# A change to a kernel

A Trainium2 kernel in raw Bass. Each change is traced through the code before it is run; then its result is given, and at the end why.

## The inputs

From the reference program:

~~~python
kernel_name = 'mk_gnn_resnorm_d1_gnn_r8_1e75c5'
_drawn_inputs = setup_inputs
def setup_inputs(seed: int=0):
    np.random.seed(seed)
    _w = jnp.asarray
    def _rec_inputs():
        import jax
        import jax.numpy as jnp
        _gk = jax.random.key(seed)
        x = -0.000202 + 1 * jax.random.normal(jax.random.fold_in(_gk, 1), (6250, 128), jnp.float32)
        _s = jax.random.randint(jax.random.fold_in(_gk, 2), (50000,), 0, 6250, jnp.int32)
        _d = jax.random.randint(jax.random.fold_in(_gk, 3), (50000,), 0, 6250, jnp.int32)
        _loop = jnp.arange(6250, dtype=jnp.int32)
        src = jnp.concatenate([_s, _d, _loop])
        dst = jnp.concatenate([_d, _s, _loop])
        _o = jnp.argsort(dst, stable=True)
        src = src[_o]
        dst = dst[_o]
        edge_attr_128 = -4.21973e-05 + 0.999841 * jax.random.normal(jax.random.fold_in(_gk, 11), (106250, 128), jnp.float32)
        return (x, src, dst, edge_attr_128)
    x, src, dst, edge_attr_128 = _rec_inputs()
    def _L0_gnn_setup():
        import jax, jax.numpy as jnp
        import numpy as np
        N_NODES = 6250
        N_EDGES = 75000
        F = 128
        LOG2 = np.float32(np.log(2.0))
        def shifted_softplus(x):
            return jax.nn.softplus(x) - LOG2
        key = jax.random.key(seed)
        k1, k2, k3, k4, k5 = jax.random.split(key, 5)
        nodes = jax.random.normal(k1, (N_NODES, F), dtype=jnp.float32)
        edges = jax.random.normal(k2, (N_EDGES, F), dtype=jnp.float32)
        edge_index = jax.random.randint(k3, (2, N_EDGES), 0, N_NODES, dtype=jnp.int32)
        W1 = jax.random.normal(k4, (F, F), dtype=jnp.float32) * np.float32(1.0 / np.sqrt(F))
        W2 = jax.random.normal(k5, (F, F), dtype=jnp.float32) * np.float32(1.0 / np.sqrt(F))
        b1 = jnp.zeros((F,), dtype=jnp.float32)
        b2 = jnp.zeros((F,), dtype=jnp.float32)
        return {'nodes': nodes, 'edges': edges, 'edge_index': edge_index, 'W1': W1, 'b1': b1, 'W2': W2, 'b2': b2}
    _L0_gnn_all = _L0_gnn_setup()
    _L0_gnn_in = {k: v for k, v in _L0_gnn_all.items() if k in ('W1', 'b1', 'W2', 'b2')}
    del _L0_gnn_all
    return {'x': x, 'src': src, 'dst': dst, 'edge_attr_128': edge_attr_128, 'L0_gnn_W1': _L0_gnn_in['W1'], 'L0_gnn_b1': _L0_gnn_in['b1'], 'L0_gnn_W2': _L0_gnn_in['W2'], 'L0_gnn_b2': _L0_gnn_in['b2']}
def setup_inputs(seed=0):
    import zlib
    import numpy as np
    out = dict(_drawn_inputs(seed))
    spreads = {'L0_gnn_b1': (0.0, 0.1), 'L0_gnn_b2': (0.0, 0.1)}
    factors = {}
    for name, (base, spread) in spreads.items():
        noise = np.random.default_rng([zlib.crc32(name.encode()), seed]).standard_normal(out[name].shape)
        drawn = base * np.exp(spread * noise) if base else spread * noise
        out[name] = jnp.asarray(drawn.astype(out[name].dtype))
    for name, factor in factors.items():
        out[name] = (out[name] * factor).astype(out[name].dtype)
    return out
~~~

## The kernel

This version passes the check below. Parts that the changes do not touch are left out, as marked.

~~~python
import math
from contextlib import ExitStack
from itertools import groupby
import numpy as np
import concourse.bass as bass
from concourse import mybir
P = 128
TILES = 4
GROUP = P * TILES
DEPTH = 4
ROUND = 4
COLS = ROUND * TILES
LN2 = math.log(2.0)
EPS = 1e-5
SPLITS = 3
BLOCKS = 49
KINDS = BLOCKS + 1
WIDTH = P + 4
CHUNKS = (52, 52, 52, 28, 24)
SIGMAS = 5.5
DRIFT = 60
FILL_ROWS = 12
REGIONS = 4
HOTS = 3
FINAL = 4
def gnn_program(nc, x, src, dst, edge, w1, b1, w2, b2, out):
    fp32, bf16 = mybir.dt.float32, mybir.dt.bfloat16
    i32, u16 = mybir.dt.int32, mybir.dt.uint16
    ALU, ACT, AX = mybir.AluOpType, mybir.ActivationFunctionType, mybir.AxisListType
    nodes, feat = x.shape
    edges = edge.shape[0]
    assert feat == P and -(-nodes // P) == BLOCKS
    groups = -(-edges // GROUP)
    whole = edges // GROUP
    assert groups == whole + 1 and sum(CHUNKS) == groups
    last_start = edges - GROUP
    repeated = whole * GROUP - last_start
    max_base = nodes - P
    late_groups = groups - P
    tail = nodes - P * (BLOCKS - 1)
    rounds = groups // ROUND
    chunk_n = len(CHUNKS)
    max_cols = max(CHUNKS) * TILES
    max_rounds = max(CHUNKS) // ROUND
    def first_group(c):
        return sum(CHUNKS[:c])
    def chunk_of(g):
        return next(c for c in range(chunk_n) if g < first_group(c + 1))
    def loops(c, b, margin):
        n0, n1 = (first_group(h) * GROUP * nodes / edges for h in (c, c + 1))
        low = max(b * P, n0 - margin if c else 0)
        return max(0, min((b + 1) * P, nodes, n1 + margin) - low)
    def share(c, b):
        n = CHUNKS[c] * GROUP - (repeated if c == chunk_n - 1 else 0)
        return n * (edges - nodes) / edges * min(P, nodes - b * P) / nodes
    def tiles_of(c, b):
        if b == BLOCKS:
            return 2 if c == chunk_n - 1 else 0
        mean = share(c, 0)
        most = mean + SIGMAS * math.sqrt(mean) + loops(c, min(b, BLOCKS - 2), DRIFT)
        return math.ceil(most / P)
    def cap(c, b):
        return P * tiles_of(c, b)
    def least(c, b):
        mean = share(c, b)
        low = max(0, mean - SIGMAS * math.sqrt(mean) + loops(c, b, -DRIFT))
        return cap(c, b) - math.ceil((cap(c, b) - low) / FILL_ROWS) * FILL_ROWS
    def extra(c):
        n = [tiles_of(c, b) for b in range(BLOCKS)]
        more = [b for b in range(BLOCKS) if n[b] > min(n)]
        assert max(n) == min(n) + 1 and more == list(range(more[0], more[0] + len(more)))
        return min(n), more[0], len(more)
    def chunk_row(c):
        return sum(cap(h, b) for h in range(c) for b in range(KINDS))
    def block_row(c, b):
        return chunk_row(c) + sum(cap(c, a) for a in range(b))
    sorted_rows = chunk_row(chunk_n) + max(CHUNKS) * GROUP
    max_k = max(tiles_of(c, b) for c in range(chunk_n) for b in range(BLOCKS))
    ctx = ExitStack()
    with ctx:
        def sb(name, shape, dtype):
            return ctx.enter_context(nc.sbuf_tensor(name, shape, dtype))
        def bank(name):
            return ctx.enter_context(nc.psum_tensor(name, [P, GROUP], fp32))
        def sem(name):
            return ctx.enter_context(nc.semaphore(name))
        def sems(name, n):
            return [sem(f"{name}{k}") for k in range(n)]
        messages = nc.dram_tensor("messages", (sorted_rows, WIDTH), fp32, kind="Internal").ap()
        dst_ids = nc.dram_tensor("dst_ids", (groups, GROUP), u16, kind="Internal").ap()
        src_ids = nc.dram_tensor("src_ids", (groups, GROUP), u16, kind="Internal").ap()
        spare = -(-(BLOCKS * P + 1 + P - nodes) // FILL_ROWS)
        table_rows = nodes + spare * FILL_ROWS
        table = nc.dram_tensor("table", (table_rows, feat), fp32, kind="Internal").ap()
        ident = sb("ident", [P, P], fp32)
        lower = sb("lower", [P, P], fp32)
        strict = sb("strict", [P, P], bf16)
        ones = sb("ones", [P, P], bf16)
        ones_f = sb("ones_f", [P, P], fp32)
        one = sb("one", [P, 1], fp32)
        eps = sb("eps", [P, 1], fp32)
        lane = sb("lane", [P, 1], fp32)
        lane_row = sb("lane_row", [P, P], fp32)
        zeros = sb("zeros", [P, FILL_ROWS * WIDTH], fp32)
        w1_sb = sb("w1_sb", [P, P], fp32)
        w2_sb = sb("w2_sb", [P, P], fp32)
        b1_col = sb("b1_col", [P, 1], fp32)
        b1_neg = sb("b1_neg", [P, 1], fp32)
        b1_rows = sb("b1_rows", [P, P], fp32)
        b2_bc = sb("b2_bc", [P, P], fp32)
        b2_part = sb("b2_part", [P, SPLITS, P], bf16)
        b2_rest = sb("b2_rest", [P, SPLITS, P], fp32)
        b2_sum = sb("b2_sum", [P, 2, P], bf16)
        b2_rows = sb("b2_rows", [P, TILES, P], bf16)
        id_n = (P, late_groups)
        id_in = [sb(f"id_in{k}", [n, 2, GROUP], i32) for k, n in enumerate(id_n)]
        id_out = [sb(f"id_out{k}", [n, GROUP], u16) for k, n in enumerate(id_n)]
        src_f = [sb(f"src_f{k}", [n, GROUP], fp32) for k, n in enumerate(id_n)]
        repeated_ids = sb("repeated_ids", [1, repeated], i32)
        lo = sb("lo", [P, 2], fp32)
        hi = sb("hi", [P, 2], fp32)
        base_f = sb("base_f", [P, 2], fp32)
        base_diag = sb("base_diag", [P, groups], fp32)
        span = sb("span", [P, 2], fp32)
        outside = sb("outside", [P, 2], fp32)
        outside_any = sb("outside_any", [P, 1], fp32)
        base_row = sb("base_row", [1, groups], i32)
        window_node = sb("window_node", [P, groups], fp32)
        over = sb("over", [1, chunk_n, 2 * BLOCKS], fp32)
        most_row = sb("most_row", [1, chunk_n, BLOCKS], fp32)
        least_row = sb("least_row", [1, chunk_n, BLOCKS], fp32)
        over_any = sb("over_any", [1, 1], fp32)
        flag = sb("flag", [1, 1], i32)
        node_i = sb("node_i", [P, groups * TILES], i32)
        block_of = sb("block_of", [P, groups * TILES], bf16)
        lane_of = sb("lane_of", [P, groups * TILES], fp32)
        kind_hot = sb("kind_hot", [P, 2, KINDS * max_cols], bf16)
        by8 = sb("by8", [P, KINDS * max_rounds, 8], bf16)
        counts = sb("counts", [P, 2, max_rounds, KINDS], bf16)
        counts_so_far = sb("counts_so_far", [P, 2, max_rounds, KINDS], bf16)
        equal = sb("equal", [P, 2, max_rounds, COLS], bf16)
        earlier = sb("earlier", [P, max_rounds, COLS], bf16)
        offset = sb("offset", [P, 2, max_cols], fp32)
        chosen = sb("chosen", [P, COLS, KINDS], fp32)
        rank_sum = sb("rank_sum", [P, 2, COLS], fp32)
        row_idx = sb("row_idx", [P, groups * TILES], i32)
        edge_sb = sb("edge_sb", [P, DEPTH, TILES, feat], fp32)
        edge_t = sb("edge_t", [P, 2, GROUP], fp32)
        id_rows = sb("id_rows", [P, DEPTH, GROUP], u16)
        window_x = sb("window_x", [P, DEPTH, feat], fp32)
        window_rest = sb("window_rest", [P, DEPTH, feat], fp32)
        window_low = sb("window_low", [P, DEPTH, feat], bf16)
        onehot = sb("onehot", [P, 2, GROUP], bf16)
        softlog = sb("softlog", [P, 2, GROUP], fp32)
        soft = sb("soft", [P, 2, GROUP], fp32)
        x_dst = sb("x_dst", [P, 2, GROUP], fp32)
        msg = sb("msg", [P, DEPTH, TILES, WIDTH], fp32)
        region = sb("region", [P, REGIONS, max_k, WIDTH], fp32)
        hot = sb("hot", [P, HOTS, max_k, P], fp32)
        y_sb = sb("y_sb", [P, BLOCKS, feat], fp32)
        stats = sb("stats", [P, BLOCKS, 6], fp32)
        mean_var = sb("mean_var", [P, BLOCKS, 2], fp32)
        std = sb("std", [P, BLOCKS], fp32)
        rstd = sb("rstd", [P, BLOCKS], fp32)
        shift = sb("shift", [P, BLOCKS], fp32)
        id_cols = sb("id_cols", [P, 2, TILES], u16)
        dst_idx = sb("dst_idx", [P, TILES], i32)
        src_col = sb("src_col", [P, TILES], fp32)
        trash_col = sb("trash_col", [P, 1], fp32)
        n_same = sb("n_same", [P, TILES], fp32)
        to_trash = sb("to_trash", [P, TILES], fp32)
        add_idx = sb("add_idx", [P, TILES], i32)
        ps_t = bank("ps_t")
        ps_h = [bank(f"ps_h{k}") for k in range(2)]
        ps_w = [bank(f"ps_w{k}") for k in range(2)]
        ps_x = bank("ps_x")
        ps_y = bank("ps_y")
        ps_r = bank("ps_r")
        dst_in = sems("dst_in", 2)
        src_in = sems("src_in", 2)
        weights_in = sem("weights_in")
        x_in = sem("x_in")
        pool_const = sem("pool_const")
        zeros_set = sem("zeros_set")
        padding_set = sem("padding_set")
        repeated_set = sem("repeated_set")
        dve_const = sem("dve_const")
        prep = sem("prep")
        ids_ready = sem("ids_ready")
        ids_saved = sem("ids_saved")
        src_ready = sem("src_ready")
        src_turned = sem("src_turned")
        diag_ready = sem("diag_ready")
        base_sum = sem("base_sum")
        base_ready = sem("base_ready")
        nodes_ready = sem("nodes_ready")
        outside_ready = sem("outside_ready")
        outside_sum = sem("outside_sum")
        b1_ready = sem("b1_ready")
        b2_shift = sem("b2_shift")
        b2_ready = sem("b2_ready")
        lanes_ready = sem("lanes_ready")
        prefilled = sems("prefilled", chunk_n)
        chunk_ready = sem("chunk_ready")
        rank_ready = sem("rank_ready")
        rank_taken = sem("rank_taken")
        rank_summed = sem("rank_summed")
        row_idx_ready = sem("row_idx_ready")
        edge_in = sems("edge_in", DEPTH)
        rows_in = sems("rows_in", DEPTH)
        window_in = sems("window_in", DEPTH)
        transposed = sem("transposed")
        edge_t_ready = sem("edge_t_ready")
        h_ready = sem("h_ready")
        abs_done = sem("abs_done")
        exp_done = sem("exp_done")
        log_ready = sem("log_ready")
        soft_ready = sem("soft_ready")
        onehot_ready = sem("onehot_ready")
# ... lines 220 to 279 left out
        for c in range(chunk_n - 1):
            begin = first_group(c + 1) + 7
            stretch = CHUNKS[c + 1] - (4 if c == chunk_n - 2 else 0)
            item_step += [begin + b * stretch // BLOCKS for b in range(BLOCKS)]
        items_at = {s: [i for i in range(loop_items) if item_step[i] == s]
                    for s in range(steps + 8)}
        last_step = max(steps, max(item_step) + 2)
        def slot(g):
            return g % DEPTH, g // DEPTH
        def scattered_by(g):
            return [16 * TILES * ((g - b) // DEPTH + 1) for b in range(DEPTH)]
        def columns(c):
            return slice(first_group(c) * TILES, first_group(c + 1) * TILES)
        def hot_view(c):
            n = CHUNKS[c] * TILES
            return kind_hot[:, c % 2, 0:KINDS * n]
        def out_views(b0, n):
            return out[b0 * P:(b0 + n) * P, :].rearrange("(b l) f -> l b f", l=P)
        def fills(c):
            found = []
            for (low, high), same in groupby(range(BLOCKS), lambda b: (least(c, b), cap(c, b))):
                same = list(same)
                n, times = len(same), (high - low) // FILL_ROWS
                place = messages[block_row(c, same[0]):block_row(c, same[-1] + 1), :].rearrange(
                    "(b r) w -> b r w", b=n)[:, low:high, :]
                found.append((place.rearrange("b (m r) w -> b m (r w)", r=FILL_ROWS),
                              zeros[0:n, :].unsqueeze(1).broadcast_to([n, times, FILL_ROWS * WIDTH])))
            return found
        def region_view(i):
            c, b = items[i]
            return messages[block_row(c, b):block_row(c, b + 1), :].rearrange("(p k) w -> p (k w)", p=P)
        def last_bank(i):
            return (ps_y, ps_t, ps_h[0], ps_h[1])[(i - loop_items) % 4]
        def counted_at(c):
            return first_group(c) // ROUND + 2
        def ranks_until(r):
            return r + sum(counted_at(c) < r for c in range(chunk_n))
        PIECES = 8
        piece_at = {}
        for c in range(chunk_n - 1):
            every = max(1, (CHUNKS[c] - 12) // PIECES)
            for j in range(PIECES):
                piece_at[first_group(c) + 4 + j * every] = (c + 1, j)
# ... lines 323 to 345 left out
            def load_edges(g):
                b, rnd = slot(g)
                if g >= DEPTH:
                    sp.wait_ge(transposed, g - DEPTH + 1)
                start = last_start if g == whole else g * GROUP
                sp.dma_start(edge_sb[:, b, :, :].rearrange("p q f -> p (q f)"),
                             edge[start:start + GROUP, :].rearrange("(p q) f -> p (q f)", q=TILES)
                             ).then_inc(edge_in[b], 16)
            def load_rows(g):
                b, rnd = slot(g)
                if g >= DEPTH:
                    sp.wait_ge(onehot_ready, g - DEPTH + 1)
                if g in (0, P):
                    sp.wait_ge(ids_saved, 16 * (g // P + 1))
                sp.dma_start(id_rows[:, b, :],
                             dst_ids[g:g + 1, :].broadcast_to([P, GROUP])).then_inc(rows_in[b], 16)
            def load_window(g):
                b, rnd = slot(g)
                if g in (0, P):
                    sp.wait_ge(base_ready, g // P + 1)
                base = sp.value_load(base_row[0:1, g:g + 1], min_val=0, max_val=max_base)
                if g >= DEPTH:
                    sp.wait_ge(x_summed, g - DEPTH + 1)
                sp.dma_start(window_x[:, b, :], x[bass.ds(base, P), :]).then_inc(window_in[b], 16)
            def load_region(i):
                c, b = items[i]
                if b == 0:
                    for d, n in enumerate(scattered_by(first_group(c + 1) - 1)):
                        sp.wait_ge(scattered[d], n)
                if i >= REGIONS:
                    sp.wait_ge(y_summed, i - REGIONS + 1)
                sp.dma_start(region[:, i % REGIONS, 0:tiles_of(c, b), :].rearrange("p k w -> p (k w)"),
                             region_view(i)).then_inc(region_in[i % REGIONS], 16)
# ... lines 379 to 515 left out
            def general_path():
                pool.drain().then_inc(g_arrived, 1)
                pool.wait_ge(g_arrived, 5)
                pool.wait_ge(g_table_set, 32)
                general(0)
                with pool.Fori(1, whole) as g:
                    general(g)
                general(whole)
# ... lines 524 to 532 left out
            def save_dst(k):
                n = id_n[k]
                act.wait_ge(dst_in[k], (16, 48)[k])
                nc.scalar.activation(id_out[k][:, :], id_in[k][:, 0, :], ACT.Copy
                                     ).then_inc(ids_ready, 1)
                act.wait_ge(ids_ready, k + 1)
                act.dma_start(dst_ids[k * P:k * P + n, :], id_out[k][:, :]).then_inc(ids_saved, 16)
            def convert_src(k):
                act.wait_ge(src_in[k], (16, 64)[k])
                nc.scalar.activation(src_f[k][:, :], id_in[k][:, 1, :], ACT.Copy
                                     ).then_inc(src_ready, 1)
            save_dst(0)
            convert_src(0)
            def copy_edge_t(g):
                act.wait_ge(transposed, g + 1)
                if g >= 2:
                    act.wait_ge(h_ready, g - 1)
                nc.scalar.activation(edge_t[:, g % 2, :], ps_t[:, :], ACT.Copy).then_inc(edge_t_ready, 1)
# ... lines 551 to 563 left out
            def copy_x_dst(g):
                act.wait_ge(x_summed, g + 1)
                if g >= 2:
                    act.wait_ge(msg_ready, g - 1)
                nc.scalar.activation(x_dst[:, g % 2, :], ps_x[:, :], ACT.Copy).then_inc(x_dst_ready, 1)
            def put_lanes(g):
                b, rnd = slot(g)
                if g == 0:
                    act.wait_ge(lanes_ready, 1)
                if g == P:
                    act.wait_ge(lanes_ready, 2)
                if g >= DEPTH:
                    act.wait_ge(scattered[b], 16 * TILES * rnd)
                nc.scalar.activation(msg[:, b, :, P:P + 1],
                                     lane_of[:, g * TILES:(g + 1) * TILES].unsqueeze(2), ACT.Copy
                                     ).then_inc(lane_put, 1)
# ... lines 580 to 601 left out
            def general(g):
                act.wait_ge(g_transposed, g + 1)
                nc.scalar.activation(edge_t[:, 0, :], ps_t[:, :], ACT.Copy).then_inc(g_edge_t, 1)
                act.wait_ge(g_h, g + 1)
                part = softlog[:, 0, :]
                nc.scalar.activation(part, ps_h[0][:, :], ACT.Abs, bias=b1_col[:, 0:1]).then_inc(g_abs, 1)
                act.wait_ge(g_abs, g + 1)
                nc.scalar.activation(part, part, ACT.Exp, scale=-1.0).then_inc(g_exp, 1)
                act.wait_ge(g_exp, g + 1)
                nc.scalar.activation(part, part, ACT.Ln, bias=one[:, 0:1]).then_inc(g_log, 1)
                act.wait_ge(g_comb, g + 1)
                nc.scalar.activation(soft[:, 1, :], ps_x[:, :], ACT.Copy).then_inc(g_summed, 1)
# ... lines 614 to 635 left out
        def _(dve):
            done = [0]
            def then(ins):
                done[0] += 1
                ins.then_inc(prep, 1)
                dve.wait_ge(prep, done[0])
# ... lines 642 to 674 left out
            def find_outside():
                then(nc.vector.tensor_tensor(span[:, :], hi[:, :], base_f[:, :], ALU.subtract))
                then(nc.vector.tensor_scalar(outside[:, :], span[:, :], float(P - 1), None, ALU.is_gt))
                nc.vector.tensor_reduce(outside_any[:, :], outside[:, :], AX.X, ALU.max
                                        ).then_inc(outside_ready, 1)
# ... lines 680 to 692 left out
            def prepare(c, j):
                n = CHUNKS[c] * TILES
                r = n // COLS
                hots, kinds = hot_view(c), block_of[:, columns(c)]
# ... lines 697 to 739 left out
            def choose(r):
                c = chunk_of(r * ROUND)
                k = r - first_group(c) // ROUND
                dve.wait_ge(rank_ready, ranks_until(r) + 1)
                hots = hot_view(c).rearrange("p (b n) -> p n b", b=KINDS)[:, k * COLS:(k + 1) * COLS, :]
                nc.vector.tensor_tensor(
                    chosen[:, :, :], ps_r[:, 0:KINDS].unsqueeze(1).broadcast_to([P, COLS, KINDS]),
                    hots, ALU.mult).then_inc(rank_taken, 1)
            def sum_chosen(r):
                c = chunk_of(r * ROUND)
                dve.wait_ge(rank_taken, ranks_until(r) + 1)
                nc.vector.tensor_reduce(rank_sum[:, r % 2, :], chosen[:, :, :], AX.X, ALU.add
                                        ).then_inc(rank_summed, 1)
            def place(r):
                c = chunk_of(r * ROUND)
                k = r - first_group(c) // ROUND
                dve.wait_ge(rank_summed, r + 1)
                nc.vector.scalar_tensor_tensor(
                    row_idx[:, r * COLS:(r + 1) * COLS], rank_sum[:, r % 2, :], float(chunk_row(c)),
                    offset[:, c % 2, k * COLS:(k + 1) * COLS], ALU.add, ALU.add
                ).then_inc(row_idx_ready, 1)
            def check_counts(c):
                dve.wait_ge(rank_ready, ranks_until(counted_at(c)) + 2)
                total = ps_r[0:1, 0:BLOCKS]
                then(nc.vector.tensor_tensor(over[:, c, 0:BLOCKS], total, most_row[:, c, :], ALU.is_gt))
                nc.vector.tensor_tensor(over[:, c, BLOCKS:2 * BLOCKS], total, least_row[:, c, :],
                                        ALU.is_lt).then_inc(rank_taken, 1)
# ... lines 767 to 788 left out
            def split_rest(g):
                b, rnd = slot(g)
                dve.wait_ge(window_in[b], 16 * (rnd + 1))
                if g >= DEPTH:
                    dve.wait_ge(x_summed, g - DEPTH + 1)
                top = window_x[:, b, :].bitcast(bf16)[:, 1::2]
                nc.vector.tensor_tensor(window_rest[:, b, :], window_x[:, b, :], top, ALU.subtract
                                        ).then_inc(rest_ready, 1)
            def split_low(g):
                b, rnd = slot(g)
                dve.wait_ge(rest_ready, g + 1)
                middle = window_rest[:, b, :].bitcast(bf16)[:, 1::2]
                nc.vector.tensor_tensor(window_low[:, b, :], window_rest[:, b, :], middle, ALU.subtract
                                        ).then_inc(low_ready, 1)
            def make_onehot(g):
                b, rnd = slot(g)
                dve.wait_ge(rows_in[b], 16 * (rnd + 1))
                if g >= 2:
                    dve.wait_ge(x_summed, g - 1)
                nc.vector.tensor_scalar(onehot[:, g % 2, :], id_rows[:, b, :], window_node[:, g:g + 1],
                                        None, ALU.is_equal).then_inc(onehot_ready, 1)
            def softplus(g):
                dve.wait_ge(log_ready, g + 1)
                if g >= 2:
                    dve.wait_ge(w_ready, g - 1)
                nc.vector.scalar_tensor_tensor(soft[:, g % 2, :], ps_h[g % 2][:, :], b1_neg[:, 0:1],
                                               softlog[:, g % 2, :], ALU.max, ALU.add
                                               ).then_inc(soft_ready, 1)
            def multiply(g):
                b, rnd = slot(g)
                dve.wait_ge(w_ready, g + 1)
                dve.wait_ge(x_dst_ready, g + 1)
                if g >= DEPTH:
                    dve.wait_ge(scattered[b], 16 * TILES * rnd)
                nc.vector.tensor_tensor(msg[:, b, :, 0:P],
                                        ps_w[g % 2][:, :].rearrange("p (q f) -> p q f", q=TILES),
                                        x_dst[:, g % 2, :].rearrange("p (q f) -> p q f", q=TILES),
                                        ALU.mult).then_inc(msg_ready, 1)
            def make_hot(i):
                c, b = items[i]
                dve.wait_ge(region_in[i % REGIONS], 16 * (i // REGIONS + 1))
                if i >= HOTS:
                    dve.wait_ge(y_summed, i - HOTS + 1)
                for k in range(tiles_of(c, b)):
                    last = nc.vector.tensor_scalar(hot[:, i % HOTS, k, :], lane_row[:, :],
                                                   region[:, i % REGIONS, k, P:P + 1], None, ALU.is_equal)
                last.then_inc(hot_ready, 1)
            def add_y(mine, sums):
                c, b = items[mine[0]]
                if mine[0] == 0:
                    dve.wait_ge(x_in, 32)
                if c:
                    dve.wait_ge(y_added, mine[-1] + 1 - BLOCKS)
                dve.wait_ge(y_summed, mine[-1] + 1)
                rows = y_sb[:, b:b + len(mine), :].rearrange("p b f -> p (b f)")
                nc.vector.tensor_tensor(rows, sums[:, 0:len(mine) * feat], rows, ALU.add
                                        ).then_inc(y_added, len(mine))
# ... lines 846 to 882 left out
            def aggregate(b0):
                n = min(FINAL, BLOCKS - b0)
                dve.wait_ge(stats_ready, b0 + n)
                for b in range(b0, b0 + n):
                    nc.vector.bn_aggr(mean_var[:, b, :], stats[:, b, :]).then_inc(mean_var_ready, 1)
            def scales(b0):
                n = min(FINAL, BLOCKS - b0)
                dve.wait_ge(std_ready, b0 + n)
                nc.vector.reciprocal(rstd[:, b0:b0 + n], std[:, b0:b0 + n]).then_inc(rstd_ready, n)
                dve.wait_ge(rstd_ready, b0 + n)
                nc.vector.scalar_tensor_tensor(shift[:, b0:b0 + n], mean_var[:, b0:b0 + n, 0], -1.0,
                                               rstd[:, b0:b0 + n], ALU.mult, ALU.mult
                                               ).then_inc(shift_ready, n)
# ... lines 896 to 963 left out
        def _(pe):
            def sum_base(k):
                n, g0 = id_n[k], k * P
                pe.wait_ge(diag_ready, k + 1)
                into = (ps_x, ps_y)[k]
                nc.tensor.matmul(into[:, 0:n], ones_f[0:n, :], base_diag[0:n, g0:g0 + n],
                                 start=True, stop=True).then_inc(base_sum, 1)
            def turn_src(k):
                n = id_n[k]
                into = (ps_w[0], ps_y)[k]
                pe.wait_ge(src_ready, k + 1)
                if k == 1:
                    pe.wait_ge(nodes_ready, 2)
                for q in range(TILES):
                    last = nc.tensor.transpose(into[:, q * P:q * P + n], src_f[k][:, q::TILES],
                                               ident[0:n, 0:n])
                last.then_inc(src_turned, 1)
            def transpose(g):
                b, rnd = slot(g)
                pe.wait_ge(edge_in[b], 16 * (rnd + 1))
                if g >= 1:
                    pe.wait_ge(edge_t_ready, g)
                for q in range(TILES):
                    last = nc.tensor.transpose(ps_t[:, q * P:(q + 1) * P], edge_sb[:, b, q, :],
                                               ident[:, :])
                last.then_inc(transposed, 1)
            def layer1(g):
                pe.wait_ge(edge_t_ready, g + 1)
                if g >= 2:
                    pe.wait_ge(soft_ready, g - 1)
                nc.tensor.matmul(ps_h[g % 2][:, :], w1_sb[:, :], edge_t[:, g % 2, :],
                                 start=True, stop=True).then_inc(h_ready, 1)
# ... lines 996 to 1022 left out
            def rank(r):
                c = chunk_of(r * ROUND)
                k = r - first_group(c) // ROUND
                if k == 0:
                    pe.wait_ge(chunk_ready, c + 1)
                if r:
                    pe.wait_ge(rank_taken, ranks_until(r))
                nc.tensor.matmul(ps_r[:, 0:KINDS], strict[:, :], counts[:, c % 2, k, :],
                                 start=True, stop=False)
                nc.tensor.matmul(ps_r[:, 0:KINDS], ones[:, :], counts_so_far[:, c % 2, k, :],
                                 start=False, stop=True).then_inc(rank_ready, 1)
            def count_chunk(c):
                k = CHUNKS[c] // ROUND - 1
                pe.wait_ge(rank_taken, ranks_until(counted_at(c)) + 1)
                nc.tensor.matmul(ps_r[:, 0:KINDS], ones[:, :], counts[:, c % 2, k, :],
                                 start=True, stop=False)
                nc.tensor.matmul(ps_r[:, 0:KINDS], ones[:, :], counts_so_far[:, c % 2, k, :],
                                 start=False, stop=True).then_inc(rank_ready, 1)
            def sum_block(i, into):
                c, b = items[i]
                pe.wait_ge(hot_ready, i + 1)
                last_k = tiles_of(c, b) - 1
                for k in range(last_k + 1):
                    last = nc.tensor.matmul(into, hot[:, i % HOTS, k, :],
                                            region[:, i % REGIONS, k, 0:feat],
                                            start=(k == 0), stop=(k == last_k))
                last.then_inc(y_summed, 1)
            def sum_blocks(mine):
                if mine and mine[0]:
                    pe.wait_ge(y_added, mine[0])
                for n, i in enumerate(mine):
                    sum_block(i, ps_y[:, n * feat:(n + 1) * feat])
            def sum_last(i):
                if i == loop_items:
                    pe.wait_ge(edge_t_ready, groups)
                    pe.wait_ge(soft_ready, groups)
                pe.wait_ge(y_added, max(loop_items, i - 3))
                sum_block(i, last_bank(i)[:, 0:feat])
# ... lines 1061 to 1117 left out
            def general_path():
                pe.drain().then_inc(g_arrived, 1)
                pe.wait_ge(g_arrived, 5)
                general(0)
                with pe.Fori(1, whole) as g:
                    general(g)
                general(whole)
# ... lines 1125 to 1127 left out
_INPUTS = ["x", "src", "dst", "edge_attr_128", "L0_gnn_W1", "L0_gnn_b1", "L0_gnn_W2", "L0_gnn_b2"]
def kernel(**inputs):
# ... lines 1130 to 1133 left out
    for name in _INPUTS:
        a = np.ascontiguousarray(inputs[name])
        arrays[f"in_{name}"] = a
        views.append(nc.dram_tensor(f"in_{name}", a.shape, mybir.dt.from_np(a.dtype),
                                    kind="ExternalInput").ap())
    shape = np.asarray(inputs["x"]).shape
    views.append(nc.dram_tensor("out", shape, mybir.dt.float32, kind="ExternalOutput").ap())
# ... lines 1141 to 1143 left out
~~~

## The check

Each version is built for the chip and then run in the instruction-level simulator with its race detector on. The run must end, and the outputs must be finite and agree with the reference within bounds. A version can fail by a data race, a semaphore race, a deadlock, NaN or inf, wrong values, a read of memory that it has not written, or a refusal by the build. The simulator fills memory that was never written with NaN and refuses most reads of bytes that still belong to an earlier tile.

## Change 1, to the kernel above

~~~diff
--- before.py
+++ after.py
@@ -16,7 +16,7 @@
 BLOCKS = 49
 KINDS = BLOCKS + 1
 WIDTH = P + 4
-CHUNKS = (52, 52, 52, 28, 24)
+CHUNKS = (40, 40, 40, 40, 28, 20)
 SIGMAS = 5.5
 DRIFT = 60
 FILL_ROWS = 12
~~~

### Trace

1. The diff has one hunk: `CHUNKS` goes from (52, 52, 52, 28, 24) to (40, 40, 40, 40, 28, 20). It alters `chunk_n` (5 to 6), `max_cols` (208 to 160), `max_rounds` (13 to 10), `tiles_of`, `cap`, `least`, `max_k`, DRAM rows, the `prefilled` semaphores, `counted_at`, `piece_at`, `item_step` and `loop_items`.

2. Sizes. `groups` = ceil(106250/512) = 208, and 4·40+28+20 = 208, so the first assert holds. Every chunk is a multiple of `ROUND` = 4, giving 10, 10, 10, 10, 7 and 5 rounds. `counted_at` needs a third round, and 5 rounds supply it.

3. Does `extra` assert? For 40 groups, `share` = 20480·0.9412·0.02048 = 394.8, and 5.5 sigma is 109.3, sum 504.0: 4 tiles. A full 128 loops gives 632.0: 5 tiles. Partial blocks need more than 7.96 loops. Chunk 1 covers nodes 1144.7 to 2469.4, so block 8 has 7.3 (4 tiles) and block 19 has 37 (5 tiles). The run is contiguous.
Chunk 4: 276.3+91.4 = 367.8 (3 tiles), 495.8 (4 tiles). Chunk 5: `repeated` = 246, n = 9994, share 192.6+76.3 = 269.0 (3 tiles), 397.0 (4 tiles). Blocks 44 to 48 are raised, contiguous, through `min(b, BLOCKS - 2)`. The assert holds.

4. Do fills go out of range? Chunk 5 block 48: low = 90.1+60.5 = 150.6, cap 512, least = 512−372 = 140. Chunk 0 plain blocks: least = 284. All are nonnegative and lie a multiple of 12 below cap. The repeated block still has 256 rows for 246 entries.

5. Space. `max_k` falls from 6 to 5, and `kind_hot`, `by8` and `counts` shrink. Of the SBUF tensors, only `over`, `most_row` and `least_row` grow, by 784 bytes together. No concern.

6. Preparation pieces. `every` is (40−12)//8 = 3, so pieces for chunk 1 run at groups 4 to 25; for chunk 5 at 164 to 178 with `every` = 2. Each ends before its chunk begins, and `c % 2` alternates as the two buffers need. The body of `prepare` is partly left out.

7. Item schedule: `begin` = 47, 87, 127, 167, 195 and `stretch` = 40, 40, 40, 28, 20−4 = 16. Chunk 0 items end at 47+48·40//49 = 86, before 87. Chunk 3 items end at 167+27 = 194. Chunk 4 items end at 195+15 = 210, the same end as 191+19 gave before.

8. How many items share a step? For stretch 16, b·16//49 is 0 for b = 0, 1, 2, 3: four items at step 195, i = 196 to 199. Later steps have three. With the old stretch 20, three was the most. Does `ps_y` hold four? `ps_y[:, n * feat:(n + 1) * feat]` reaches column 512, exactly one bank, so yes.

9. Does `HOTS` = 3 hold four? `make_hot(199)` runs `dve.wait_ge(y_summed, i - HOTS + 1)`, that is y_summed ≥ 197: item 196 of the same step must already be summed. With three per step, the third waited only for an item of an earlier step.

10. Can PE sum item 196 then? `sum_blocks([196..199])` first waits y_added ≥ 196, so item 195 (step 194) must have gone through `add_y` on VectorE. VectorE is a strict FIFO by the Trainium skill, and the wait stands in its stream. If the step's `make_hot` calls precede the previous `add_y`, or any VectorE work PE needs before that `sum_blocks`, then `make_hot(199)` waits on PE and PE waits on work queued behind it. Neither wait could then be met.

11. Is that order certain? The main loops are left out. `last_step = max(steps, max(item_step) + 2)` suggests staged work: load or hot, sum, add. Only an `add_y` placed first, with PE summing before needing later VectorE work, would escape. An unseen assert on step length would instead refuse the build.

12. SP's side: `load_region(199)` waits y_summed ≥ 196, all earlier items; it too waits closer to the front than before, while edge loads follow it on the same queue.

13. Weighing: sizes, asserts and capacities close. The remaining fault is the four-item step against three `hot` slots, which makes VectorE wait inside a step for PE work of that step, near group 195. The forecast is a hang, with doubt because the issuing order is not printed.

Verdict before the run: it deadlocks (chance of passing: 27 in 100).

### Result

The version deadlocked.

~~~text
DeadlockException: Deadlock detected!
simulate(): machine quiescent with 9 timeline(s) still parked — deadlock:
  Core 0: PE waits for DVE, DVE waits for PE.
  The program has branches, so an instruction said to be still to come may never run.
  Core 0: PE is stuck at I-25862 (EventSemaphore, just before kernel.py:1046): y_added (Sem174) is 195 and must be >= 196. DVE I-17124 (TensorTensor, kernel.py:844) would add 1, but comes 5 instructions after I-17117, where DVE is stuck; 65 more instructions would add to it.
  Core 0: DVE is stuck at I-17117 (TensorScalarPtr, kernel.py:833): y_summed (Sem173) is 196 and must be >= 197. PE I-25865 (Matmult, kernel.py:1046) would add 1, but comes 3 instructions after I-25862, where PE is stuck; 97 more instructions would add to it.
  Core 0: ACT is stuck at I-10802 (EventSemaphore, just before kernel.py:568): x_summed (Sem159) is 193 and must be >= 194. PE I-25892 (Matmult, kernel.py:1006) would add 1, but comes 25 instructions after I-25862, where PE is stuck; 14 more instructions would add to it.
  Core 0: PL is stuck at I-7500 (RegisterMove, just before kernel.py:494): msg_ready (Sem162) is 192 and must be >= 193. DVE I-17131 (TensorTensor, kernel.py:823) would add 1, but comes 9 instructions after I-17117, where DVE is stuck; 15 more instructions would add to it.
  Core 0: SP is stuck at I-4
~~~

## Trying a fix

Step 9 found it. On DVE, `make_hot(199)` needs `y_summed` ≥ 197 and has 196; PE needs `y_added` ≥ 196 and has 195, and that `add_y` follows `make_hot(199)`. A fourth `hot` slot lowers DVE's wait to 196, already met, keeping `CHUNKS`.

~~~diff
--- before.py
+++ after.py
@@ -22,5 +22,5 @@
 FILL_ROWS = 12
 REGIONS = 4
-HOTS = 3
+HOTS = 4
 FINAL = 4
 def gnn_program(nc, x, src, dst, edge, w1, b1, w2, b2, out):
~~~

Item 199 then waits only for item 195, summed in the previous step. Later loop steps hold three items, and `ps_y` and `REGIONS` already hold four. `hot` takes 10240 bytes per partition against 9216 in the passing kernel, while `kind_hot` alone gives back 9600. What could remain is SP's cut line, perhaps a region wait of its own, or a later fault in left-out scheduling; both look less likely than a pass. Chance of passing: 85 in 100.

The patched version passed the check.

The run confirms that four `hot` slots end the deadlock, as the forecast expected; the patched version was not run on a chip. The patch cures the fault and keeps `CHUNKS`. It gives up 2560 bytes per partition for the fourth slot and removes no overlap. The forecast's worry about SP or a later fault did not come true. The `stretch` expression is another place to mend, which was not tried. No printed assert ties items per step to `HOTS`.

## Why change 1 failed

The rule comes from the slot arithmetic, `dve.wait_ge(y_summed, i - HOTS + 1)`, and in-order VectorE issue, which the Trainium skill states as strict FIFO. When `make_hot` for a step stands ahead of the previous step's `add_y`, a step may hold no more items than `hot` has slots. Before the change, `stretch` was 24 − 4 = 20 for the last loop chunk and no step held more than three.

A chip would be harmed too (not run): neither semaphore can advance, and the Trainium skill lists unsatisfiable semaphore waits as a cause of hangs.

The trace in hindsight. The forecast was right. Steps 8 to 10 decided it, and they hold. Step 10's condition, "If the step's `make_hot` calls precede the previous `add_y`", rested on left-out loops, as step 11 said. The result settles it: the `add_y` comes 5 instructions after the stuck `make_hot`. Step 11's other doubt, an unseen build assert, is settled as well, since the program was built and simulated. The patched version changed only `HOTS` and passed, so the sizes and asserts weighed in steps 2 to 6 hid no second fault that this check finds.

To carry over. When a chunk-size change alters how many items a pipeline step carries, compare the largest count per step with each buffer's slots, and check whether the slot wait needs a consumer blocked by later work on the waiting engine's in-order queue.
